# Softmax denominators: per-block row sums moved from ones-matmuls to VectorE/GpSimd accumulation, with one ones-matmul per head and query chunk

A Trainium2 kernel in raw Bass, reviewed for correctness before it was run.

## The reference

~~~python
import numpy as np
import jax
import jax.numpy as jnp
def _softmax(x, axis=-1):
    return jax.nn.softmax(x, axis=axis)
def _gelu(x):
    return jax.nn.gelu(x, approximate=True)
def _silu(x):
    return jax.nn.silu(x)
def _sigmoid(x):
    return jax.nn.sigmoid(x)
def _layernorm(x, axis=-1, eps=1e-05):
    m = jnp.mean(x, axis=axis, keepdims=True)
    v = jnp.var(x, axis=axis, keepdims=True)
    return (x - m) / jnp.sqrt(v + eps)
def _scatter_add(tgt, idx, src, axis=0):
    return tgt.at[idx].add(src)
def _segment_sum(src, seg, n):
    return jax.ops.segment_sum(src, seg, n)
kernel_name = 'mk_prb_d2_jaxref_r4_923ec0'
def setup_inputs(seed: int=0):
    np.random.seed(seed)
    _w = jnp.asarray
    def _L0_attn_setup():
        import jax, jax.numpy as jnp
        import numpy as np
        B, T, D, H = (2, 512, 512, 16)
        DH = D // H
        ROPE_BASE = 10000.0
        def _rope(x, cos, sin):
            x0 = x[..., 0::2]
            x1 = x[..., 1::2]
            r0 = cos * x0 - sin * x1
            r1 = sin * x0 + cos * x1
            return jnp.stack((r0, r1), axis=-1).reshape(x.shape)
        key = jax.random.key(seed)
        ks = jax.random.split(key, 5)
        s = D ** (-0.5)
        return {'X': jax.random.normal(ks[0], (B, T, D), dtype=jnp.float32), 'Wq': jax.random.normal(ks[1], (D, D), dtype=jnp.float32) * s, 'Wk': jax.random.normal(ks[2], (D, D), dtype=jnp.float32) * s, 'Wv': jax.random.normal(ks[3], (D, D), dtype=jnp.float32) * s, 'Wo': jax.random.normal(ks[4], (D, D), dtype=jnp.float32) * s}
    _L0_attn_in = _L0_attn_setup()
    def _L0_ffn_setup():
        import jax, jax.numpy as jnp
        import numpy as np
        DIM_IN = 512
        DIM_HIDDEN = 2048
        key = jax.random.key(seed)
        k_x, k_g, k_u, k_d = jax.random.split(key, 4)
        s_in = 1.0 / np.sqrt(DIM_IN)
        s_hid = 1.0 / np.sqrt(DIM_HIDDEN)
        x = jax.random.normal(k_x, (4, 512, DIM_IN), dtype=jnp.float32)
        w_gate = jax.random.uniform(k_g, (DIM_HIDDEN, DIM_IN), jnp.float32, -s_in, s_in)
        w_up = jax.random.uniform(k_u, (DIM_HIDDEN, DIM_IN), jnp.float32, -s_in, s_in)
        w_down = jax.random.uniform(k_d, (DIM_IN, DIM_HIDDEN), jnp.float32, -s_hid, s_hid)
        return {'x': x, 'w_gate': w_gate, 'w_up': w_up, 'w_down': w_down}
    _L0_ffn_in = _L0_ffn_setup()
    def _L1_attn_setup():
        import jax, jax.numpy as jnp
        import numpy as np
        D_MODEL = 512
        N_HEADS = 16
        HEAD_DIM = D_MODEL // N_HEADS
        BATCH = 2
        SEQ = 512
        def apply_rope(x):
            b, h, t, d = x.shape
            half = d // 2
            pos = jnp.arange(t, dtype=x.dtype)[:, None]
            inv_freq = 1.0 / 10000.0 ** (jnp.arange(half, dtype=x.dtype) / half)
            angles = pos * inv_freq[None, :]
            sin = jnp.sin(angles)[None, None]
            cos = jnp.cos(angles)[None, None]
            x1, x2 = (x[..., :half], x[..., half:])
            return jnp.concatenate([x1 * cos - x2 * sin, x1 * sin + x2 * cos], axis=-1)
        key = jax.random.key(seed)
        ks = jax.random.split(key, 5)
        scale = 1.0 / np.sqrt(D_MODEL)
        x = jax.random.normal(ks[0], (BATCH, SEQ, D_MODEL), dtype=jnp.float32)
        Wq = jax.random.normal(ks[1], (D_MODEL, D_MODEL), dtype=jnp.float32) * scale
        Wk = jax.random.normal(ks[2], (D_MODEL, D_MODEL), dtype=jnp.float32) * scale
        Wv = jax.random.normal(ks[3], (D_MODEL, D_MODEL), dtype=jnp.float32) * scale
        Wo = jax.random.normal(ks[4], (D_MODEL, D_MODEL), dtype=jnp.float32) * scale
        return {'x': x, 'Wq': Wq, 'Wk': Wk, 'Wv': Wv, 'Wo': Wo}
    _L1_attn_in = _L1_attn_setup()
    def _L1_ffn_setup():
        import jax, jax.numpy as jnp
        import numpy as np
        HIDDEN = 512
        INTER = 1408
        B, S = (2, 512)
        def _ternary(key, shape):
            return jax.random.randint(key, shape, -1, 2).astype(jnp.float32)
        key = jax.random.key(seed)
        ks = jax.random.split(key, 7)
        x = jax.random.normal(ks[0], (B, S, HIDDEN), dtype=jnp.float32)
        gate_w = _ternary(ks[1], (INTER, HIDDEN))
        up_w = _ternary(ks[2], (INTER, HIDDEN))
        down_w = _ternary(ks[3], (HIDDEN, INTER))
        gate_s = jax.random.uniform(ks[4], (INTER,), minval=0.01, maxval=0.1, dtype=jnp.float32)
        up_s = jax.random.uniform(ks[5], (INTER,), minval=0.01, maxval=0.1, dtype=jnp.float32)
        down_s = jax.random.uniform(ks[6], (HIDDEN,), minval=0.01, maxval=0.1, dtype=jnp.float32)
        return {'x': x, 'gate_w': gate_w, 'up_w': up_w, 'down_w': down_w, 'gate_s': gate_s, 'up_s': up_s, 'down_s': down_s}
    _L1_ffn_in = _L1_ffn_setup()
    _d = {'L0_attn_X': _L0_attn_in['X'], 'L0_attn_Wq': _L0_attn_in['Wq'], 'L0_attn_Wk': _L0_attn_in['Wk'], 'L0_attn_Wv': _L0_attn_in['Wv'], 'L0_attn_Wo': _L0_attn_in['Wo'], 'L0_ffn_w_gate': _L0_ffn_in['w_gate'], 'L0_ffn_w_up': _L0_ffn_in['w_up'], 'L0_ffn_w_down': _L0_ffn_in['w_down'], 'L1_attn_Wq': _L1_attn_in['Wq'], 'L1_attn_Wk': _L1_attn_in['Wk'], 'L1_attn_Wv': _L1_attn_in['Wv'], 'L1_attn_Wo': _L1_attn_in['Wo'], 'L1_ffn_gate_w': _L1_ffn_in['gate_w'], 'L1_ffn_up_w': _L1_ffn_in['up_w'], 'L1_ffn_down_w': _L1_ffn_in['down_w'], 'L1_ffn_gate_s': _L1_ffn_in['gate_s'], 'L1_ffn_up_s': _L1_ffn_in['up_s'], 'L1_ffn_down_s': _L1_ffn_in['down_s']}
    _x0 = _d['L0_attn_X']
    _d['L0_attn_X'] = jax.random.normal(jax.random.fold_in(jax.random.key(seed), 1), (2, 1024, 512), dtype=_x0.dtype)
    del _x0
    return _d
def reference(L0_attn_X, L0_attn_Wq, L0_attn_Wk, L0_attn_Wv, L0_attn_Wo, L0_ffn_w_gate, L0_ffn_w_up, L0_ffn_w_down, L1_attn_Wq, L1_attn_Wk, L1_attn_Wv, L1_attn_Wo, L1_ffn_gate_w, L1_ffn_up_w, L1_ffn_down_w, L1_ffn_gate_s, L1_ffn_up_s, L1_ffn_down_s):
    def _L0_attn_ref(X, Wq, Wk, Wv, Wo):
        import jax, jax.numpy as jnp
        import numpy as np
        B, T, D, H = (2, 512, 512, 16)
        DH = D // H
        ROPE_BASE = 10000.0
        def _rope(x, cos, sin):
            x0 = x[..., 0::2]
            x1 = x[..., 1::2]
            r0 = cos * x0 - sin * x1
            r1 = sin * x0 + cos * x1
            return jnp.stack((r0, r1), axis=-1).reshape(x.shape)
        b, t, d = X.shape
        Q = X @ Wq.T
        K = X @ Wk.T
        V = X @ Wv.T
        Qh = Q.reshape(b, t, H, DH).transpose(0, 2, 1, 3)
        Kh = K.reshape(b, t, H, DH).transpose(0, 2, 1, 3)
        Vh = V.reshape(b, t, H, DH).transpose(0, 2, 1, 3)
        theta = ROPE_BASE ** (-2.0 * jnp.arange(DH // 2, dtype=jnp.float32) / DH)
        angles = jnp.arange(t, dtype=jnp.float32)[:, None] * theta[None, :]
        cos = jnp.cos(angles).astype(X.dtype)
        sin = jnp.sin(angles).astype(X.dtype)
        Qr = _rope(Qh, cos, sin)
        Kr = _rope(Kh, cos, sin)
        scores = jnp.einsum('bhqd,bhkd->bhqk', Qr, Kr) * DH ** (-0.5)
        causal = jnp.triu(jnp.ones((t, t), dtype=bool), 1)
        scores = jnp.where(causal, jnp.finfo(scores.dtype).min, scores)
        pattern = jax.nn.softmax(scores, axis=-1)
        heads = jnp.einsum('bhqk,bhkd->bqhd', pattern, Vh).reshape(b, t, d)
        return heads @ Wo.T
    def _L0_ffn_ref(x, w_gate, w_up, w_down):
        import jax, jax.numpy as jnp
        import numpy as np
        DIM_IN = 512
        DIM_HIDDEN = 2048
        gate = jnp.einsum('bsd,hd->bsh', x, w_gate)
        up = jnp.einsum('bsd,hd->bsh', x, w_up)
        gated = jax.nn.silu(gate) * up
        return jnp.einsum('bsh,dh->bsd', gated, w_down)
    def _L1_attn_ref(x, Wq, Wk, Wv, Wo):
        import jax, jax.numpy as jnp
        import numpy as np
        D_MODEL = 512
        N_HEADS = 16
        HEAD_DIM = D_MODEL // N_HEADS
        BATCH = 2
        SEQ = 512
        def apply_rope(x):
            b, h, t, d = x.shape
            half = d // 2
            pos = jnp.arange(t, dtype=x.dtype)[:, None]
            inv_freq = 1.0 / 10000.0 ** (jnp.arange(half, dtype=x.dtype) / half)
            angles = pos * inv_freq[None, :]
            sin = jnp.sin(angles)[None, None]
            cos = jnp.cos(angles)[None, None]
            x1, x2 = (x[..., :half], x[..., half:])
            return jnp.concatenate([x1 * cos - x2 * sin, x1 * sin + x2 * cos], axis=-1)
        b, t, _ = x.shape
        def proj(W):
            y = jnp.einsum('btd,ed->bte', x, W)
            return y.reshape(b, t, N_HEADS, HEAD_DIM).transpose(0, 2, 1, 3)
        q = apply_rope(proj(Wq))
        k = apply_rope(proj(Wk))
        v = proj(Wv)
        scores = jnp.einsum('bhqd,bhkd->bhqk', q, k) / np.sqrt(HEAD_DIM)
        causal = jnp.tril(jnp.ones((t, t), dtype=bool))
        scores = jnp.where(causal[None, None], scores, -jnp.inf)
        attn = jax.nn.softmax(scores, axis=-1)
        out = jnp.einsum('bhqk,bhkd->bhqd', attn, v)
        out = out.transpose(0, 2, 1, 3).reshape(b, t, D_MODEL)
        return jnp.einsum('btd,ed->bte', out, Wo)
    def _L1_ffn_ref(x, gate_w, up_w, down_w, gate_s, up_s, down_s):
        import jax, jax.numpy as jnp
        import numpy as np
        HIDDEN = 512
        INTER = 1408
        B, S = (2, 512)
        def _ternary(key, shape):
            return jax.random.randint(key, shape, -1, 2).astype(jnp.float32)
        b, s, h = x.shape
        xf = x.reshape(b * s, h)
        g = jnp.einsum('th,ih->ti', xf, gate_w) * gate_s
        u = jnp.einsum('th,ih->ti', xf, up_w) * up_s
        hdn = jax.nn.silu(g) * u
        out = jnp.einsum('ti,hi->th', hdn, down_w) * down_s
        return out.reshape(b, s, -1)
    x = L0_attn_X
    xn = _layernorm(x, axis=-1)
    x = x + _L0_attn_ref(xn, L0_attn_Wq, L0_attn_Wk, L0_attn_Wv, L0_attn_Wo) + _L0_ffn_ref(xn, L0_ffn_w_gate, L0_ffn_w_up, L0_ffn_w_down)
    xn = _layernorm(x, axis=-1)
    x = x + _L1_attn_ref(xn, L1_attn_Wq, L1_attn_Wk, L1_attn_Wv, L1_attn_Wo) + _L1_ffn_ref(xn, L1_ffn_gate_w, L1_ffn_up_w, L1_ffn_down_w, L1_ffn_gate_s, L1_ffn_up_s, L1_ffn_down_s)
    return x
_drawn_inputs = setup_inputs
def setup_inputs(seed=0):
    import zlib
    import numpy as np
    out = dict(_drawn_inputs(seed))
    spreads = {}
    factors = {}
    for name, (base, spread) in spreads.items():
        noise = np.random.default_rng([zlib.crc32(name.encode()), seed]).standard_normal(out[name].shape)
        drawn = base * np.exp(spread * noise) if base else spread * noise
        out[name] = jnp.asarray(drawn.astype(out[name].dtype))
    for name, factor in factors.items():
        out[name] = (out[name] * factor).astype(out[name].dtype)
    return out
~~~

## The kernel before

This version passed the check below.

Parts that the change does not touch are left out, as marked.

~~~python
from contextlib import ExitStack
import concourse.bass as bass
from concourse import mybir
P = 128
B, T, D = 2, 1024, 512
H, DH = 16, 32
HG = P // DH
NG = H // HG
KC = D // P
RT = T // P
W = 512
NC = T // W
TPC = W // P
F0, F1 = 2048, 1408
CH = (F0 // P, F1 // P)
PAIRS = (2, 1)
EPS = 1e-5
SCALE = float(DH) ** -0.5
MASKED = -1e38
STACK = 3 * DH
SHIFT = STACK + 2
F32, F32R, BF16 = mybir.dt.float32, mybir.dt.float32r, mybir.dt.bfloat16
ALU = mybir.AluOpType
ACT = mybir.ActivationFunctionType
AX = mybir.AxisListType
NAT = [(qb, part, (min(qb + 1, TPC) if part == 0 else qb + 1 - TPC) * P)
       for qb in range(RT) for part in range(1 + (qb >= TPC))]
SETS = [(c, kb) for c in range(NC) for kb in range(TPC * (c + 1))]
GU_PARTS = 3
def mlp(layer, sizes):
    out, downs = [], []
    for j, nfc in enumerate(sizes):
        for blk in range(NC):
            for fc in range(nfc):
                last = blk == NC - 1 and fc == nfc - 1
                out += [[("part", "gate", j, blk, fc, k)] for k in range(GU_PARTS - 1)]
                out.append([("gate", j, blk, fc, nfc)] + [("w", "G")] * last)
                out, downs = out + downs, []
                out += [[("part", "up", j, blk, fc, k)] for k in range(GU_PARTS - 1)]
                out.append([("up", j, blk, fc, nfc), ("gated", j, blk, fc, nfc)] + [("w", "U")] * last)
            for i in range(TPC):
                downs.append([("down", j, blk, i, nfc), ("add_down", j, blk, i, nfc)])
            if blk == NC - 1:
                downs[-1].append(("w", "D"))
    return out + downs
def natural():
    return [[("nat", h, u)] for h in range(HG) for u in range(len(NAT))]
def weighted():
    st = [[[("st", 0, h) for h in two] for two in ((0, 1), (2, 3))]]
    for i in range(1, len(SETS) + 1):
        scores = [("st", i, h) for h in range(HG)] if i < len(SETS) else []
        now = [scores[:2] + [("pv", i - 1)], scores[2:] + [("sums", i - 1)]]
        c, kb = SETS[i - 1]
        if kb == TPC * (c + 1) - 1:
            now[-1].append(("heads", c))
        st.append(now)
    return st
def projections():
    proj = [[("proj", t)] + [("turn", t - 1)] * (t > 0) for t in range(2 * NC)]
    proj[-1].append(("turn", 2 * NC - 1))
    proj[0].insert(0, ("v_slice", 1))
    return proj
def output(c):
    return [[("wo", c, i), ("add_wo", c, i)] for i in range(TPC)]
def norms(layer, tiles, ahead=1):
    out = []
    for k, rt in enumerate(tiles):
        now = [("xn", layer, rt)] if k == 0 else []
        now += [("xn", layer, tiles[k + 1])] if k + 1 < len(tiles) else []
        out.append(now + [("norm", rt)])
    return out
FILL = {"turn0": (6, 26, 8, 4), "turn1": (4, 14, 4, 4), "tail0": (6, 26, 8, 14), "tail1": (6, 34, 8, 10)}
ENDS = ("rprpsxpxpxxwwwwD", "rprpsxpxpxxwwwwD")
SINGLES = {"turn0": (2, 2), "turn1": (2,), "tail0": (2, 2), "tail1": (2, 2, 1)}
def turn(layer, tail):
    name = ("turn", "tail")[tail] + str(layer)
    pieces = mlp(layer, SINGLES[name])
    a, b, c, d = FILL[name]
    e = len(pieces) - a - b - c - d
    take = iter(pieces)
    def some(k):
        return [next(take) for _ in range(k)]
    out = ([[("v_load", 1)]] if tail and layer == 0 else []) + some(a)
    nat = merged(natural(), some(b))
    if layer == 0:
        nat.insert(20, [("w", "A")])
        nat.append([("w", "O")])
    else:
        nat.insert(8, [("w", "O")])
# ... lines 90 to 123 left out
def opening(layer):
    out = []
    if layer == 0:
        out = [("v_load", 0), ("stats", 0, 0), ("v_weights", 0)]
        out += [x for piece in norms(0, range(TPC)) for x in piece] + [("keep", 0)]
    proj = [("proj", t) for t in range(2 * NC)]
    values = [("values", rt) for rt in range(RT)]
    later = norms(layer, range(TPC, RT))
    out += [("stats", layer, 1), proj[0]] + values[:2]
    for k in range(TPC):
        out += later[k] + values[k + 2:k + 3] * (k < 2)
    out += [("keep", 1)] * (layer == 0)
    out += [("turn", 0), proj[1], values[4], ("turn", 1), proj[2], values[5], values[6], ("turn", 2), proj[3], values[7], ("turn", 3)]
    for k, x in enumerate(out):
        if x[0] == "values":
            out[k] = x + (max(0, sum(y[0] == "norm" and y[1] >= TPC for y in out[:k]) - max(0, x[1] + 1 - TPC)),)
    return out + [("v_slice", 0)]
ADDS = {
    "v_load": {"d_wv": 16},
    "v_weights": {"d_rope": 16, "v_wv": 1, "g_wv": 1},
    "stats": {"v_chain": 2 * TPC + 5, "v_var": 1, "a_std": 1},
    "keep": {"a_keep": 1},
    "x_next": {"d_x0": 16, "d_x1": 16},
    "xn": {"v_xn": 1},
    "norm": {"p_xt": 1, "a_xh": 1, "v_dfree": 1},
    "values": {"p_v": 1, "a_val": 1},
    "v_slice": {"d_v": 16},
    "proj": {"p_proj": 1, "v_cos": 1, "v_swap": 1, "g_sin": 1},
    "turn": {"v_rope": 1, "a_rh": 1, "g_rl": 1},
    "nat": {"p_nat": 1, "v_max": 1},
    "shift": {"v_chain": 2, "v_m": 1, "p_shift": 1, "v_shift": 1, "d_shift": 32},
    "st": {"p_st": 1, "a_exp": 1},
    "pv": {},
    "sums": {"p_pv": 1},
    "heads": {"a_heads": 1},
    "recip": {"v_recip": 1},
    "scaled": {"v_heads": 1, "a_ah": 1, "g_al": 1},
    "wo": {"p_wo": 1},
    "add_wo": {"v_dfree": 1},
    "part": {},
    "gate": {"p_gate": 1, "a_tanh": 1},
    "up": {"p_up": 1},
    "gated": {"v_gate": 1, "v_h": 1, "a_hh": 1, "g_hl": 1},
    "down": {"p_down": 1},
    "add_down": {"v_dfree": 1},
    "w": {"a_hi": 1, "g_lo": 1},
    "store": {},
}
STACKS = 3 * 16
SLOTS = {"open0": "", "turn0": "A0 G1 U0 O1 D0 G1 U0 D1", "tail0": "A0 G1 U0 O1 D0 G1 U0 D1",
         "open1": "", "turn1": "O1 A0 G0 U1 D0", "tail1": "O1 A0 G1 U0 D1 G0 U1 D0 G1 U0 D1"}
SPLITS_OPEN = "ADGU"
SEMS = sorted({x for a in ADDS.values() for x in a} | {"raw0", "g_ds", "raw1", "d_x0", "d_x1", "d_out"} | {f"d_stack{h}" for h in range(HG)})
CREDIT = {s: 0 if s[0] == "d" or s[:3] == "raw" else 1 for s in SEMS}
CREDIT.update(v_dfree=2, g_hl=2, d_out=16)
class Count:
    def __init__(self):
        self.n = dict(CREDIT)
        self.n["a_hi"] += len(SPLITS_OPEN)
        self.n["g_lo"] += len(SPLITS_OPEN)
        for s_ in ("raw0", "d_x0", "d_x1"):
            self.n[s_] += 16 if s_ == "raw0" else 0
# ... lines 186 to 224 left out
REGIONS = []
for _l in (0, 1):
    REGIONS += [(f"open{_l}", opening(_l), 1), (f"turn{_l}", turn(_l, False), NG - 1), (f"tail{_l}", turn(_l, True), 1)]
LAYER = {region: int(region[-1]) for region, _, _ in REGIONS}
MLP_STEP = {"turn0": 2 * PAIRS[0], "turn1": 2 * PAIRS[1]}
# ... lines 230 to 254 left out
SIZES_OF = tuple(SINGLES[f"turn{_l}"] * (NG - 1) + SINGLES[f"tail{_l}"] for _l in (0, 1))
PLAN, SCALED = plan_loads()
def last_splits(region):
# ... lines 258 to 265 left out
    if i == 0:
        ways.append(list(SPLITS_OPEN))
    ways = ["".join(x[0] for x in w_) for w_ in ways]
    return {k: min(len(w_) - 1 - w_.rfind(k) if k in w_ else 0 for w_ in ways) for k in "AOGUD"}
PER_BATCH = total(REGIONS)
def two_layers(nc, x, wqk, wo, wv, wgate, wup, wdown, rope, scales, down_s, out):
    ctx = ExitStack()
    with ctx:
        def sb(name, shape, dt=F32):
            return ctx.enter_context(nc.sbuf_tensor(name, shape, dt))
        def bank(name):
            return ctx.enter_context(nc.psum_tensor(name, [P, W], F32))
        sem = {s: ctx.enter_context(nc.semaphore(s)) for s in SEMS}
        s_const = ctx.enter_context(nc.semaphore("s_const"))
        d_const = ctx.enter_context(nc.semaphore("d_const"))
        s_vconst = ctx.enter_context(nc.semaphore("s_vconst"))
        xres = sb("xres", [P, RT, D])
        xh, xl = sb("xh", [P, KC, T], F32R), sb("xl", [P, KC, T], F32R)
        val = sb("val", [P, RT, D])
        vh = sb("vh", [P, RT, P])
        raw = sb("raw", [P, 2, 2 * W])
        wqkh, wqkl = sb("wqkh", [P, 2, KC, P], F32R), sb("wqkl", [P, 2, KC, P], F32R)
        woh, wol = sb("woh", [P, D], F32R), sb("wol", [P, D], F32R)
        wgh, wgl = sb("wgh", [P, 2, KC, P], F32R), sb("wgl", [P, 2, KC, P], F32R)
        wuh, wul = sb("wuh", [P, 2, KC, P], F32R), sb("wul", [P, 2, KC, P], F32R)
        wdh, wdl = sb("wdh", [P, 2, D], F32R), sb("wdl", [P, 2, D], F32R)
        QS, KS = sb("QS", [P, HG, T], F32R), sb("KS", [P, HG, T], F32R)
        wvh = QS[:, 0:2, :].rearrange("p a (b n) -> p (a b) n", n=D)
        wvl = QS[:, 2:4, :].rearrange("p a (b n) -> p (a b) n", n=D)
        swapped = sb("swapped", [P, 2, W])
        trig = sb("trig", [P, 2, T])
        wv_raw = trig[:, :, :].rearrange("p a (b n) -> p (a b) n", n=D)
        pr = sb("pr", [P, 8, W])
        flat_h = [pr[:, 2 * NC * k:2 * NC * k + NC, :].rearrange("p c n -> p (c n)") for k in range(2)]
        flat_l = [pr[:, 2 * NC * k + NC:2 * NC * (k + 1), :].rearrange("p c n -> p (c n)") for k in range(2)]
        xn = sb("xn", [P, 2, D])
        heads, denom = sb("heads", [P, W]), sb("denom", [P, W])
        ah, al = sb("ah", [P, W], F32R), sb("al", [P, W], F32R)
        tt = sb("tt", [P, 2, W])
        hh, hl = sb("hh", [P, 2, W], F32R), sb("hl", [P, 2, W], F32R)
        ds = sb("ds", [P, D])
        ident = sb("ident", [P, P])
        ident_b = sb("ident_b", [P, P], BF16)
        mask_q, mask_k = sb("mask_q", [P, P], BF16), sb("mask_k", [P, P], BF16)
        ones = sb("ones", [P, DH])
        mp = sb("mp", [P, HG * RT, 2])
        mx = sb("mx", [P, HG * RT])
        mm = sb("mm", [P, P // (HG * RT), HG * RT])
        mt = sb("mt", [2 * HG * RT, P], F32R)
        stat6 = sb("stat6", [P, RT, 6])
        mv = sb("mv", [P, RT, 2])
        st = sb("st", [P, NC, 6, TPC])
        sc = sb("sc", [P, CH[1], 2])
        half_gs, both_s = sb("half_gs", [P, CH[1]]), sb("both_s", [P, CH[1]])
        S = [bank("S0"), bank("S1")]
        G, U = bank("G"), bank("U")
        Dk = [bank("D0"), bank("D1")]
        O, E = bank("O"), bank("E")
        NB = S + [O, E]
        SPLIT_TO = {"A": (wqkh, wqkl), "O": (woh, wol), "G": (wgh, wgl), "U": (wuh, wul), "D": (wdh, wdl)}
        SIZE = {"A": 2 * W, "O": W, "G": 2 * W, "U": 2 * W, "D": 2 * W}
        FREED_BY = {"A": "p_proj", "O": "p_wo", "G": "p_gate", "U": "p_up", "D": "p_down"}
        def flat(t):
            return t[:, :] if len(t.shape) == 2 else t[:, :, :].rearrange("p a b -> p (a b)") \
                if len(t.shape) == 3 else t[:, :, :, :].rearrange("p a b c -> p (a b c)")
        FIRST = {"A": raw[:, 0, :], "D": tt[:, :, :].rearrange("p a b -> p (a b)"),
                 "G": pr[:, 4:6, :].rearrange("p a b -> p (a b)"), "U": pr[:, 6:8, :].rearrange("p a b -> p (a b)")}
        d_first = {k: ctx.enter_context(nc.semaphore(f"d_first_{k}")) for k in SPLITS_OPEN[1:]}
        def load(sp, kind, at, dst, done):
            dst = dst[:, 0:SIZE[kind]]
            if kind in "AO":
                src = (wqk if kind == "A" else wo)[bass.ds(at, 1), :, :].rearrange("a p n -> p (a n)")
            else:
                src = {"G": wgate, "U": wup, "D": wdown}[kind][bass.ds(at, 2), :, :].rearrange("a p n -> p a n")
                dst = dst.rearrange("p (a n) -> p a n", a=2)
            sp.dma_start(dst, src).then_inc(sem[done] if done else d_first[kind], 16)
        def walk(eng, part):
            with eng.Fori(0, B) as b:
                n = Count()
                n.eng, n.b = eng, b
                n.loops.append((b, PER_BATCH))
                n.part = part
                for region, steps, times in REGIONS:
# ... lines 349 to 353 left out
                    if times == 1:
                        walk_steps(n, steps)
                        continue
                    start = dict(n.n)
                    with eng.Fori(0, times) as g:
                        per = total([(region, steps, 1)])
                        n.loops.append((g, per))
                        n.bases = {}
                        n.turns = n.turns_w = g
                        walk_steps(n, steps)
                        n.loops.pop()
                    for k in start:
                        n.n[k] = start[k] + times * (n.n[k] - start[k])
        def walk_steps(n, steps):
            for s in steps:
                if s[0] in n.part:
                    n.part[s[0]](n, *s[1:])
                n.did(s, n.region)
                if s[0] == "w":
                    n.w_ready[s[1]] = n.n["g_lo"]
        def chunk(n, j, fc):
            at = n.turns * (2 * PAIRS[1]) + (2 * j + fc)
            return bass.ds(at, 1)
        def proj_bank(n, t):
            return S[t % 2] if n.region[:4] == "open" else NB[t]
        block = ctx.enter_context(nc.Block())
        @block.sync
        def _(sp):
            for s in SEMS:
                if CREDIT[s]:
                    sp.sem_inc(sem[s], CREDIT[s])
            sp.dma_start(sc[:, :, :], scales).then_inc(d_const, 16)
            sp.dma_start(ds[:, :], down_s).then_inc(d_const, 16)
            load(sp, "A", 0, raw[:, 0, :], "raw0")
            for kind in SPLITS_OPEN[1:]:
                load(sp, kind, 0, FIRST[kind], None)
            for c in range(NC):
                sp.dma_start(val[:, c * TPC:(c + 1) * TPC, :], x[0, c * W:(c + 1) * W, :].rearrange("(t p) d -> p t d", p=P)) \
                    .then_inc(sem[f"d_x{c}"], 16)
# ... lines 393 to 395 left out
            def v_load(n, layer):
                sp.wait_ge(sem["g_rl"], n("g_rl"))
                sp.dma_start(wv_raw, wv[layer].rearrange("p (c n) -> p c n", c=KC)).then_inc(sem["d_wv"], 16)
            def v_weights(n, layer):
                sp.wait_ge(sem["g_wv"], n("g_wv", 1))
                sp.dma_start(trig[:, :, :], rope[layer]).then_inc(sem["d_rope"], 16)
# ... lines 402 to 409 left out
            def v_slice(n, ahead):
                sp.wait_ge(sem["p_pv"], n("p_pv"))
                sp.wait_ge(sem["a_val"], n("a_val"))
                sp.dma_start(vh[:, :, :], val[:, :, bass.ds((n.turns + ahead) * P, P)]).then_inc(sem["d_v"], 16)
            def turn_(n, t):
                if t % NC < NC - 1:
                    return
# ... lines 417 to 421 left out
                for h in range(HG):
                    for r, src in enumerate(flats):
                        sp.dma_start((KS, QS)[qk][r * DH:(r + 1) * DH, h, :].bitcast(F32),
                                     src[qk][h * DH:(h + 1) * DH, :]).then_inc(sem[f"d_stack{h}"], 16)
            def shift(n):
                sp.wait_ge(sem["v_shift"], n("v_shift", 1))
                for k in range(2):
                    sp.dma_start(QS[STACK + k:STACK + k + 1, :, :].rearrange("o h (q n) -> o (h q) n", n=P).bitcast(F32),
                                 mt[k * HG * RT:(k + 1) * HG * RT, :].bitcast(F32)).then_inc(sem["d_shift"], 16)
            def w(n, kind):
                slot, nxt, at = PLAN[n.region][n.split]
# ... lines 433 to 444 left out
        def _(act):
            def stats(n, layer, c):
                act.wait_ge(sem["v_var"], n("v_var", 1))
                act.activation(st[:, c, 1, :], st[:, c, 0, :], ACT.Sqrt).then_inc(sem["a_std"], 1)
            def keep(n, c):
                act.wait_ge(sem[f"d_x{c}"], n(f"d_x{c}", 16))
                act.wait_ge(sem["d_out"], n("d_out"))
                act.copy(xres[:, c * TPC:(c + 1) * TPC, :], val[:, c * TPC:(c + 1) * TPC, :]) \
                    .then_inc(sem["a_keep"], 1)
            def norm(n, rt):
                act.wait_ge(sem["p_xt"], n("p_xt", 1))
                act.copy(xh[:, :, rt * P:(rt + 1) * P], Dk[n.dk()][:, :].rearrange("p (c n) -> p c n", c=KC)) \
                    .then_inc(sem["a_xh"], 1)
            def values(n, rt, behind):
                act.wait_ge(sem["p_v"], n("p_v", 1))
                if n.layer == 0 and rt % TPC == 0:
                    act.wait_ge(sem["a_keep"], n("a_keep"))
                act.copy(val[:, rt, :], (O, E)[rt % 2][:, :]).then_inc(sem["a_val"], 1)
            def other_bank(n, *_):
                n.dk()
            def turn_(n, t):
                act.wait_ge(sem["v_rope"], n("v_rope", 1))
                cols = slice((t % NC) * W, (t % NC + 1) * W)
                act.copy(flat_h[t // NC][:, cols].bitcast(F32R), flat_l[t // NC][:, cols]).then_inc(sem["a_rh"], 1)
            def st_(n, i, h):
                c, kb = SETS[i]
                skip = max(0, kb - TPC * c) * P
                act.wait_ge(sem["p_st"], n("p_st", 1))
                act.wait_ge(sem["p_pv"], n("p_pv"))
                act.activation(pr[:, (i * HG + h) % 8, skip:W], S[h % 2][:, skip:W], ACT.Exp, scale=SCALE) \
                    .then_inc(sem["a_exp"], 1)
            def heads_(n, c):
                act.wait_ge(sem["p_pv"], n("p_pv"))
                act.wait_ge(sem["g_al"], n("g_al"))
                act.copy(heads[:, :], O[:, :])
                act.copy(denom[:, :], E[:, :]).then_inc(sem["a_heads"], 1)
            def scaled(n, c):
                act.wait_ge(sem["v_heads"], n("v_heads", 1))
                act.wait_ge(sem["p_wo"], n("p_wo"))
                act.copy(ah[:, :], heads[:, :]).then_inc(sem["a_ah"], 1)
            def gate(n, j, blk, fc, nfc):
                act.wait_ge(sem["p_gate"], n("p_gate", 1))
                act.wait_ge(sem["g_hl"], n("g_hl", -1))
                par = (blk * nfc + fc) % 2
                act.activation(tt[:, par, :], G[:, :], ACT.Tanh,
                               scale=half_gs[:, chunk(n, j, fc)] if n.layer else 0.5).then_inc(sem["a_tanh"], 1)
            def gated(n, j, blk, fc, nfc):
                act.wait_ge(sem["v_h"], n("v_h", 1))
                act.wait_ge(sem["p_down"], n("p_down"))
# ... lines 494 to 510 left out
        def _(pool):
            pool.wait_ge(d_const, 32)
            pool.memset(ident[:, :], 1.0).then_inc(s_const, 1)
            pool.memset(ident_b[:, :], 1.0).then_inc(s_const, 1)
            pool.memset(mask_q[:, :], 0.0).then_inc(s_const, 1)
            pool.memset(mask_k[:, :], 0.0).then_inc(s_const, 1)
            pool.wait_ge(s_const, 4)
            for t in (ident, ident_b):
                pool.affine_select(out=t[:, :], in_=t[:, :], pattern=[[1, P]], compare_op=ALU.is_equal, fill=0.0,
# ... lines 520 to 527 left out
            for i, kind in enumerate(SPLITS_OPEN):
                pool.wait_ge(sem["a_hi"], CREDIT["a_hi"] + i + 1)
                low(kind, FIRST[kind]).then_inc(sem["g_lo"], 1)
            def v_weights(n, layer):
                pool.wait_ge(sem["v_wv"], n("v_wv", 1))
                pool.tensor_tensor(wvl, wv_raw, wvh.bitcast(F32), ALU.subtract).then_inc(sem["g_wv"], 1)
            def w(n, kind):
                slot = PLAN[n.region][n.split][0]
                if SCALED[n.region, n.split]:
                    pool.wait_ge(sem[f"raw{slot}"], n(f"raw{slot}", 16))
                    for fc in range(2):
                        half = raw[:, slot, fc * D:(fc + 1) * D]
                        ins = pool.tensor_tensor(half, half, ds[:, :], ALU.mult)
                    ins.then_inc(sem["g_ds"], 1)
                pool.wait_ge(sem["a_hi"], n("a_hi", 1))
                low(kind, raw[:, slot, :]).then_inc(sem["g_lo"], 1)
            def gated(n, j, blk, fc, nfc):
                pool.wait_ge(sem["a_hh"], n("a_hh", 1))
                pool.tensor_tensor(hl[:, fc, :], tt[:, (blk * nfc + fc) % 2, :], hh[:, fc, :].bitcast(F32), ALU.subtract) \
                    .then_inc(sem["g_hl"], 1)
            def proj(n, t):
                pool.wait_ge(sem["v_swap"], n("v_swap", 1))
                sw = swapped[:, t % 2, :]
                pool.tensor_tensor(sw, sw, trig[:, 1, (t % NC) * W:(t % NC + 1) * W], ALU.mult).then_inc(sem["g_sin"], 1)
            def turn_(n, t):
                pool.wait_ge(sem["a_rh"], n("a_rh", 1))
                cols = slice((t % NC) * W, (t % NC + 1) * W)
                lo = flat_l[t // NC][:, cols]
                pool.tensor_tensor(lo.bitcast(F32R), lo, flat_h[t // NC][:, cols], ALU.subtract).then_inc(sem["g_rl"], 1)
            def scaled(n, c):
                pool.wait_ge(sem["a_ah"], n("a_ah", 1))
                pool.tensor_tensor(al[:, :], heads[:, :], ah[:, :].bitcast(F32), ALU.subtract).then_inc(sem["g_al"], 1)
            walk(pool, dict(v_weights=v_weights, w=w, gated=gated, proj=proj, turn=turn_, scaled=scaled))
        @block.vector
        def _(dve):
            dve.memset(ones[:, :], 1.0)
            dve.memset(mp[:, :, :], -3e38)
            dve.memset(mm[:, :, :], 0.0)
            dve.memset(KS[STACK:P, :, :].bitcast(F32), 1.0)
            dve.wait_ge(d_const, 32)
            dve.tensor_scalar(half_gs[:, :], sc[:, :, 0], 0.5, None, ALU.mult).then_inc(s_vconst, 1)
            dve.wait_ge(s_vconst, 1)
            dve.tensor_tensor(both_s[:, :], half_gs[:, :], sc[:, :, 1], ALU.mult).then_inc(s_vconst, 1)
            dve.wait_ge(s_vconst, 2)
            def linker(n):
                k = [0]
                def link(ins, ordered=True):
                    k[0] += 1
                    ins.then_inc(sem["v_chain"], 1)
                    if ordered:
                        dve.wait_ge(sem["v_chain"], n("v_chain", k[0]))
                return link
            def v_weights(n, layer):
                dve.wait_ge(sem["d_wv"], n("d_wv"))
                dve.wait_ge(sem["p_st"], n("p_st"))
                dve.tensor_copy(wvh, wv_raw).then_inc(sem["v_wv"], 1)
            def stats(n, layer, c):
                link = linker(n)
                if layer == 0:
# ... lines 587 to 594 left out
                for rt in tiles:
                    link(dve.bn_aggr(mv[:, rt, :], stat6[:, rt, :]), rt == tiles[-1])
                dve.tensor_scalar(t[:, 0, :], mv[:, tiles[0]:tiles[-1] + 1, 1], EPS, None, ALU.add).then_inc(sem["v_var"], 1)
                dve.wait_ge(sem["v_var"], n("v_var", 1))
                dve.wait_ge(sem["a_std"], n("a_std", 1))
# ... lines 600 to 603 left out
                link(dve.tensor_scalar(t[:, 5, :], t[:, 3, :], 2.0, None, ALU.mult))
            def xn_(n, layer, rt):
                dve.wait_ge(sem["p_xt"], n("p_xt", -1 if rt % TPC > 1 else 0))
                dve.tensor_scalar(xn[:, rt % 2, :], (xres if layer else val)[:, rt, :], mv[:, rt, 0:1],
                                  st[:, rt // TPC, 5, rt % TPC:rt % TPC + 1], ALU.subtract, ALU.mult).then_inc(sem["v_xn"], 1)
            def norm(n, rt):
                dve.wait_ge(sem["a_xh"], n("a_xh", 1))
                dve.tensor_tensor(xl[:, :, rt * P:(rt + 1) * P],
                                  Dk[n.dk()][:, :].rearrange("p (c n) -> p c n", c=KC),
                                  xh[:, :, rt * P:(rt + 1) * P].bitcast(F32), ALU.subtract) \
                    .then_inc(sem["v_dfree"], 1)
            def proj(n, t):
                cols = slice((t % NC) * W, (t % NC + 1) * W)
                if t == 0:
# ... lines 618 to 622 left out
                dve.stream_shuffle(swapped[:, t % 2, :], src[:, :], [i ^ 1 for i in range(32)]).then_inc(sem["v_swap"], 1)
            def turn_(n, t):
                turned = flat_l[t // NC][:, (t % NC) * W:(t % NC + 1) * W]
                ahead = -1 if n.region[:4] == "turn" and t < 2 * NC - 1 else 0
                dve.wait_ge(sem["v_cos"], n("v_cos", ahead))
                dve.wait_ge(sem["g_sin"], n("g_sin", ahead))
                dve.tensor_tensor(turned, turned, swapped[:, t % 2, :], ALU.add).then_inc(sem["v_rope"], 1)
            def nat(n, h, u):
                qb, part, w_ = NAT[u]
                dve.wait_ge(sem["p_nat"], n("p_nat", 1))
                dve.tensor_reduce(mp[:, h * RT + qb, part:part + 1], NB[(h * len(NAT) + u) % 4][:, 0:w_], AX.X, ALU.max) \
                    .then_inc(sem["v_max"], 1)
            def shift(n):
                link = linker(n)
                dve.wait_ge(sem["v_max"], n("v_max"))
                link(dve.tensor_reduce(mx[:, :], mp[:, :, :], AX.X, ALU.max))
                link(dve.tensor_scalar(mm[:, 0, :].bitcast(F32R), mx[:, :], -1.0, None, ALU.mult))
                dve.scalar_tensor_tensor(mm[:, 1, :], mx[:, :], -1.0, mm[:, 0, :], ALU.mult, ALU.subtract) \
                    .then_inc(sem["v_m"], 1)
                dve.wait_ge(sem["p_shift"], n("p_shift", 1))
                dve.tensor_copy(mt[:, :], E[0:2 * HG * RT, 0:P]).then_inc(sem["v_shift"], 1)
            def recip(n, c, k):
                dve.wait_ge(sem["a_heads"], n("a_heads"))
                half = slice(k * W // 2, (k + 1) * W // 2)
                dve.reciprocal(denom[:, half], denom[:, half]).then_inc(sem["v_recip"], 1)
            def scaled(n, c):
                dve.wait_ge(sem["v_recip"], n("v_recip"))
                dve.tensor_tensor(heads[:, :], heads[:, :], denom[:, :], ALU.mult).then_inc(sem["v_heads"], 1)
            def add(n, done, rt):
                dve.wait_ge(sem[done], n(done))
                dve.wait_ge(sem["v_dfree"], n("v_dfree"))
                d = Dk[n.dk()]
                dve.tensor_tensor(xres[:, rt, :], d[:, :], xres[:, rt, :], ALU.add).then_inc(sem["v_dfree"], 1)
            def add_wo(n, c, i):
                add(n, "p_wo", c * TPC + i)
            def add_down(n, j, blk, i, nfc):
                add(n, "p_down", blk * TPC + i)
            def gated(n, j, blk, fc, nfc):
                t = tt[:, (blk * nfc + fc) % 2, :]
                dve.wait_ge(sem["a_tanh"], n("a_tanh"))
                dve.scalar_tensor_tensor(t, t, 1.0, G[:, :], ALU.add, ALU.mult).then_inc(sem["v_gate"], 1)
                dve.wait_ge(sem["v_gate"], n("v_gate", 1))
                dve.wait_ge(sem["p_up"], n("p_up"))
                dve.scalar_tensor_tensor(t, t, both_s[:, chunk(n, j, fc)] if n.layer else 0.5, U[:, :],
                                         ALU.mult, ALU.mult).then_inc(sem["v_h"], 1)
            walk(dve, dict(v_weights=v_weights, stats=stats, xn=xn_, norm=norm, proj=proj, turn=turn_, nat=nat, shift=shift,
                           recip=recip, scaled=scaled, add_wo=add_wo, add_down=add_down, gated=gated))
        @block.tensor
        def _(pe):
            pe.wait_ge(s_const, 8)
            pe.wait_ge(s_vconst, 2)
            def three(dst, terms, k=0, parts=1):
                seq = [m for (ah_, al_), (bh, bl) in terms for m in ((ah_, bh), (ah_, bl), (al_, bh))]
                size = len(seq) // parts
                for i in range(k * size, (k + 1) * size):
                    a, b_ = seq[i]
                    ins = pe.matmul(dst, a, b_, start=i == 0, stop=i == len(seq) - 1)
                return ins
            def norm(n, rt):
                pe.wait_ge(sem["v_xn"], n("v_xn", -1 if rt % TPC < TPC - 1 else 0))
                pe.wait_ge(sem["v_dfree"], n("v_dfree", -1))
                d = Dk[n.dk()]
                for c in range(KC):
                    ins = pe.transpose(d[:, c * P:(c + 1) * P], xn[:, rt % 2, c * P:(c + 1) * P], ident[:, :])
                ins.then_inc(sem["p_xt"], 1)
            def values(n, rt, behind):
                if rt == 0:
                    pe.wait_ge(sem["g_wv"], n("g_wv"))
                pe.wait_ge(sem["v_dfree"], n("v_dfree", -behind))
                if rt < 2:
                    pe.wait_ge(sem["a_heads"], n("a_heads"))
# ... lines 694 to 696 left out
                three((O, E)[rt % 2][:, :], [((xh[:, c, rows], xl[:, c, rows]), (wvh[:, c, :], wvl[:, c, :]))
                                             for c in range(KC)]).then_inc(sem["p_v"], 1)
            def proj(n, t):
                if t == 0:
                    pe.wait_ge(sem["g_lo"], n.ready("A"))
                if n.region[:4] == "open":
                    pe.wait_ge(sem["v_dfree"], n("v_dfree"))
                if t < 2:
                    pe.wait_ge(sem["a_exp"], n("a_exp"))
                else:
                    if n.region[:4] == "open":
# ... lines 708 to 712 left out
                three(proj_bank(n, t)[:, :], [((wqkh[:, qk, c, :], wqkl[:, qk, c, :]), (xh[:, c, cols], xl[:, c, cols]))
                                       for c in range(KC)]).then_inc(sem["p_proj"], 1)
            def nat(n, h, u):
                if u == 0:
                    pe.wait_ge(sem[f"d_stack{h}"], n(f"d_stack{h}"))
# ... lines 718 to 730 left out
                if masked:
                    ins = pe.matmul(s[:, diag:diag + P], ident_b[:, :], mask_q[:, :], start=False, stop=True)
                ins.then_inc(sem["p_nat"], 1)
            def shift(n):
                pe.wait_ge(sem["v_m"], n("v_m", 1))
                pe.transpose(E[:, 0:P], mm[:, :, :].rearrange("p a b -> p (a b)"), ident[:, :]) \
                    .then_inc(sem["p_shift"], 1)
            def st_(n, i, h):
                c, kb = SETS[i]
                if i == 0 and h == 0:
                    pe.wait_ge(sem["d_shift"], n("d_shift"))
                skip = max(0, kb - TPC * c) * P
                first = min(skip, W - 2 * P)
                if i or h >= 2:
                    pe.wait_ge(sem["a_exp"], n("a_exp", -1))
                masked = kb >= TPC * c
                s = S[h % 2]
                ins = pe.matmul(s[:, first:W], KS[0:SHIFT, h, kb * P:(kb + 1) * P],
                                QS[0:SHIFT, h, c * W + first:(c + 1) * W], start=True, stop=not masked)
                if masked:
                    ins = pe.matmul(s[:, skip:skip + P], ident_b[:, :], mask_k[:, :], start=False, stop=True)
                ins.then_inc(sem["p_st"], 1)
            def pv(n, i):
                c, kb = SETS[i]
                skip = max(0, kb - TPC * c) * P
                if i == 0:
                    pe.wait_ge(sem["d_v"], n("d_v"))
                if kb == 0:
                    pe.wait_ge(sem["a_heads"], n("a_heads"))
                pe.wait_ge(sem["a_exp"], n("a_exp", -2 if i < len(SETS) - 1 else 0))
                for h in range(HG):
                    pe.matmul(O[h * DH:(h + 1) * DH, skip:W], vh[:, kb, h * DH:(h + 1) * DH],
                              pr[:, (i * HG + h) % 8, skip:W], start=kb == 0, stop=kb == TPC * (c + 1) - 1)
            def sums(n, i):
                c, kb = SETS[i]
                skip = max(0, kb - TPC * c) * P
                for h in range(HG):
                    ins = pe.matmul(E[h * DH:(h + 1) * DH, skip:W], ones[:, :], pr[:, (i * HG + h) % 8, skip:W],
                                    start=kb == 0, stop=kb == TPC * (c + 1) - 1)
                ins.then_inc(sem["p_pv"], 1)
            def wo_(n, c, i):
                if c == 0 and i == 0:
                    pe.wait_ge(sem["g_lo"], n.ready("O"))
                if i == 0:
                    pe.wait_ge(sem["g_al"], n("g_al"))
                pe.wait_ge(sem["v_dfree"], n("v_dfree", -1))
                rows = slice(i * P, (i + 1) * P)
                three(Dk[n.dk()][:, :], [((ah[:, rows], al[:, rows]), (woh[:, :], wol[:, :]))]) \
                    .then_inc(sem["p_wo"], 1)
            def gate_up(n, kind, j, blk, fc, k):
                wh, wl, dst, w_kind, free = {"gate": (wgh, wgl, G, "G", "v_gate"), "up": (wuh, wul, U, "U", "v_h")}[kind]
                if k == 0 and blk == 0 and fc == 0:
                    pe.wait_ge(sem["g_lo"], n.ready(w_kind))
                if k == 0:
                    pe.wait_ge(sem[free], n(free))
# ... lines 786 to 807 left out
def kernel(**inputs):
# ... lines 809 to 839 left out
    args = [nc.dram_tensor(k, v.shape, mybir.dt.from_np(v.dtype), kind="ExternalInput").ap()
            for k, v in arrays.items()]
    args.append(nc.dram_tensor("out_dram", (B, T, D), F32, kind="ExternalOutput").ap())
# ... lines 843 to 845 left out
~~~

## The change

The denominators used to cost four ones-matmuls per key block on TensorE. Now the exponentials of the first key block are written straight into four accumulators, `acc[h]`. VectorE adds the later blocks for heads 0 and 1 and GpSimd adds them for heads 2 and 3. One ones-matmul per head and chunk then reduces over partitions into `E`, with new semaphores `v_acc`, `g_acc` and `p_sum`, and `xn` reused as two of the accumulators.

~~~diff
--- before.py
+++ after.py
@@ -48,13 +48,13 @@
 def weighted():
     st = [[[("st", 0, h) for h in two] for two in ((0, 1), (2, 3))]]
     for i in range(1, len(SETS) + 1):
         scores = [("st", i, h) for h in range(HG)] if i < len(SETS) else []
-        now = [scores[:2] + [("pv", i - 1)], scores[2:] + [("sums", i - 1)]]
         c, kb = SETS[i - 1]
+        behind = [("pv", i - 1)] + [("acc", i - 1)] * (kb > 0)
         if kb == TPC * (c + 1) - 1:
-            now[-1].append(("heads", c))
-        st.append(now)
+            behind += [("sums", c), ("heads", c)]
+        st.append([scores[:2] + behind, scores[2:]])
     return st
 def projections():
     proj = [[("proj", t)] + [("turn", t - 1)] * (t > 0) for t in range(2 * NC)]
     proj[-1].append(("turn", 2 * NC - 1))
@@ -152,10 +152,11 @@
     "turn": {"v_rope": 1, "a_rh": 1, "g_rl": 1},
     "nat": {"p_nat": 1, "v_max": 1},
     "shift": {"v_chain": 2, "v_m": 1, "p_shift": 1, "v_shift": 1, "d_shift": 32},
     "st": {"p_st": 1, "a_exp": 1},
-    "pv": {},
-    "sums": {"p_pv": 1},
+    "pv": {"p_pv": 1},
+    "acc": {"v_acc": 1, "g_acc": 1},
+    "sums": {"p_sum": 1},
     "heads": {"a_heads": 1},
     "recip": {"v_recip": 1},
     "scaled": {"v_heads": 1, "a_ah": 1, "g_al": 1},
     "wo": {"p_wo": 1},
@@ -294,12 +295,14 @@
         wvl = QS[:, 2:4, :].rearrange("p a (b n) -> p (a b) n", n=D)
         swapped = sb("swapped", [P, 2, W])
         trig = sb("trig", [P, 2, T])
         wv_raw = trig[:, :, :].rearrange("p a (b n) -> p (a b) n", n=D)
+        xn = sb("xn", [P, 2, D])
         pr = sb("pr", [P, 8, W])
         flat_h = [pr[:, 2 * NC * k:2 * NC * k + NC, :].rearrange("p c n -> p (c n)") for k in range(2)]
         flat_l = [pr[:, 2 * NC * k + NC:2 * NC * (k + 1), :].rearrange("p c n -> p (c n)") for k in range(2)]
-        xn = sb("xn", [P, 2, D])
+        acc_more = sb("acc_more", [P, HG - 2, W])
+        acc = [xn[:, h, :] for h in range(2)] + [acc_more[:, h, :] for h in range(HG - 2)]
         heads, denom = sb("heads", [P, W]), sb("denom", [P, W])
         ah, al = sb("ah", [P, W], F32R), sb("al", [P, W], F32R)
         tt = sb("tt", [P, 2, W])
         hh, hl = sb("hh", [P, 2, W], F32R), sb("hl", [P, 2, W], F32R)
@@ -373,8 +376,19 @@
                     n.w_ready[s[1]] = n.n["g_lo"]
         def chunk(n, j, fc):
             at = n.turns * (2 * PAIRS[1]) + (2 * j + fc)
             return bass.ds(at, 1)
+        def exps(i, h):
+            return acc[h] if SETS[i][1] == 0 else pr[:, (i * HG + h) % 8, :]
+        def accumulate(eng, n, i, done, mine):
+            c, kb = SETS[i]
+            skip = max(0, kb - TPC * c) * P
+            eng.wait_ge(sem["a_exp"], n("a_exp", -2 if i < len(SETS) - 1 else 0))
+            eng.wait_ge(sem["p_pv"], n("p_pv", -1))
+            eng.wait_ge(sem[done], n(done))
+            for h in mine:
+                ins = eng.tensor_tensor(acc[h][:, skip:W], acc[h][:, skip:W], exps(i, h)[:, skip:W], ALU.add)
+            ins.then_inc(sem[done], 1)
         def proj_bank(n, t):
             return S[t % 2] if n.region[:4] == "open" else NB[t]
         block = ctx.enter_context(nc.Block())
         @block.sync
@@ -469,13 +483,18 @@
             def st_(n, i, h):
                 c, kb = SETS[i]
                 skip = max(0, kb - TPC * c) * P
                 act.wait_ge(sem["p_st"], n("p_st", 1))
-                act.wait_ge(sem["p_pv"], n("p_pv"))
-                act.activation(pr[:, (i * HG + h) % 8, skip:W], S[h % 2][:, skip:W], ACT.Exp, scale=SCALE) \
+                if kb == 0:
+                    act.wait_ge(sem["p_sum"], n("p_sum", 1 if c else 0))
+                else:
+                    act.wait_ge(sem["p_pv"], n("p_pv"))
+                    act.wait_ge(sem["v_acc"], n("v_acc"))
+                    act.wait_ge(sem["g_acc"], n("g_acc"))
+                act.activation(exps(i, h)[:, skip:W], S[h % 2][:, skip:W], ACT.Exp, scale=SCALE) \
                     .then_inc(sem["a_exp"], 1)
             def heads_(n, c):
-                act.wait_ge(sem["p_pv"], n("p_pv"))
+                act.wait_ge(sem["p_sum"], n("p_sum"))
                 act.wait_ge(sem["g_al"], n("g_al"))
                 act.copy(heads[:, :], O[:, :])
                 act.copy(denom[:, :], E[:, :]).then_inc(sem["a_heads"], 1)
             def scaled(n, c):
@@ -556,9 +575,11 @@
                 pool.tensor_tensor(lo.bitcast(F32R), lo, flat_h[t // NC][:, cols], ALU.subtract).then_inc(sem["g_rl"], 1)
             def scaled(n, c):
                 pool.wait_ge(sem["a_ah"], n("a_ah", 1))
                 pool.tensor_tensor(al[:, :], heads[:, :], ah[:, :].bitcast(F32), ALU.subtract).then_inc(sem["g_al"], 1)
-            walk(pool, dict(v_weights=v_weights, w=w, gated=gated, proj=proj, turn=turn_, scaled=scaled))
+            def acc_(n, i):
+                accumulate(pool, n, i, "g_acc", range(2, HG))
+            walk(pool, dict(acc=acc_, v_weights=v_weights, w=w, gated=gated, proj=proj, turn=turn_, scaled=scaled))
         @block.vector
         def _(dve):
             dve.memset(ones[:, :], 1.0)
             dve.memset(mp[:, :, :], -3e38)
@@ -640,8 +661,10 @@
                 dve.scalar_tensor_tensor(mm[:, 1, :], mx[:, :], -1.0, mm[:, 0, :], ALU.mult, ALU.subtract) \
                     .then_inc(sem["v_m"], 1)
                 dve.wait_ge(sem["p_shift"], n("p_shift", 1))
                 dve.tensor_copy(mt[:, :], E[0:2 * HG * RT, 0:P]).then_inc(sem["v_shift"], 1)
+            def acc_(n, i):
+                accumulate(dve, n, i, "v_acc", range(2))
             def recip(n, c, k):
                 dve.wait_ge(sem["a_heads"], n("a_heads"))
                 half = slice(k * W // 2, (k + 1) * W // 2)
                 dve.reciprocal(denom[:, half], denom[:, half]).then_inc(sem["v_recip"], 1)
@@ -664,9 +687,9 @@
                 dve.wait_ge(sem["v_gate"], n("v_gate", 1))
                 dve.wait_ge(sem["p_up"], n("p_up"))
                 dve.scalar_tensor_tensor(t, t, both_s[:, chunk(n, j, fc)] if n.layer else 0.5, U[:, :],
                                          ALU.mult, ALU.mult).then_inc(sem["v_h"], 1)
-            walk(dve, dict(v_weights=v_weights, stats=stats, xn=xn_, norm=norm, proj=proj, turn=turn_, nat=nat, shift=shift,
+            walk(dve, dict(acc=acc_, v_weights=v_weights, stats=stats, xn=xn_, norm=norm, proj=proj, turn=turn_, nat=nat, shift=shift,
                            recip=recip, scaled=scaled, add_wo=add_wo, add_down=add_down, gated=gated))
         @block.tensor
         def _(pe):
             pe.wait_ge(s_const, 8)
@@ -758,17 +781,17 @@
                 if kb == 0:
                     pe.wait_ge(sem["a_heads"], n("a_heads"))
                 pe.wait_ge(sem["a_exp"], n("a_exp", -2 if i < len(SETS) - 1 else 0))
                 for h in range(HG):
-                    pe.matmul(O[h * DH:(h + 1) * DH, skip:W], vh[:, kb, h * DH:(h + 1) * DH],
-                              pr[:, (i * HG + h) % 8, skip:W], start=kb == 0, stop=kb == TPC * (c + 1) - 1)
-            def sums(n, i):
-                c, kb = SETS[i]
-                skip = max(0, kb - TPC * c) * P
+                    ins = pe.matmul(O[h * DH:(h + 1) * DH, skip:W], vh[:, kb, h * DH:(h + 1) * DH],
+                                    exps(i, h)[:, skip:W], start=kb == 0, stop=kb == TPC * (c + 1) - 1)
+                ins.then_inc(sem["p_pv"], 1)
+            def sums(n, c):
+                pe.wait_ge(sem["v_acc"], n("v_acc"))
+                pe.wait_ge(sem["g_acc"], n("g_acc"))
                 for h in range(HG):
-                    ins = pe.matmul(E[h * DH:(h + 1) * DH, skip:W], ones[:, :], pr[:, (i * HG + h) % 8, skip:W],
-                                    start=kb == 0, stop=kb == TPC * (c + 1) - 1)
-                ins.then_inc(sem["p_pv"], 1)
+                    ins = pe.matmul(E[h * DH:(h + 1) * DH, :], ones[:, :], acc[h], start=True, stop=True)
+                ins.then_inc(sem["p_sum"], 1)
             def wo_(n, c, i):
                 if c == 0 and i == 0:
                     pe.wait_ge(sem["g_lo"], n.ready("O"))
                 if i == 0:
~~~

## The check

The check is the build for the chip, then a run in the instruction-level simulator with its race detector on. The run must end, and the outputs must be finite and agree with the reference within bounds. The ways it can end:

A. it passes
B. a data race: two accesses to the same memory (SBUF, PSUM or DRAM) that nothing orders, a PSUM bank conflict among them
C. a semaphore race: a wait that different increments can meet, or an increment or clear that is not ordered with a wait and can change what the wait sees
D. deadlock or hang: instructions wait on each other for ever, whether the build finds the cycle, the simulator stops, or the run times out
E. NaN or inf turns up in an output or on the way
F. wrong values: finite, but they differ from the reference by more than the check allows
G. a read of memory that was never written or still holds another tile's data, or an access out of bounds
H. the build refuses the kernel: no space, an operand or instruction that the hardware rules do not allow, or a check of the builder such as low-precision accumulation
I. the chip stops the program with an error

## The review, before the run

**Method.** `walk_steps` calls a step's function and then `n.did(...)`. So `n(s)` counts every step listed earlier, and `n(s, 1)` names one further increment. Counts include the credit of 1, as `self.n = dict(CREDIT)` shows.

**Least trusted: the new wait in ACT `st_`.** It reads `act.wait_ge(sem["p_sum"], n("p_sum", 1 if c else 0))` and runs for every head when `kb == 0`. `SETS` has chunk 0 at i = 0..3 and chunk 1 at i = 4..11. The steps around i = 4 come from `st.append([scores[:2] + behind, scores[2:]])`:

st(4,0), st(4,1), pv(3), acc(3), sums(0), heads(0), st(4,2), st(4,3).

In the first group of the first batch:
- At st(4,0) and st(4,1), `sums(0)` is not yet counted, so `n("p_sum")` is 1 and the wait is ≥ 2. That is `sums(0)`, as intended. PE can reach it: `pv(3)` and `acc(3)` wait on `a_exp` with -2, which needs only exps through (3,3).
- At st(4,2), `sums(0)` is already counted, so `n("p_sum")` is 2 and the wait becomes ≥ 3. The third unit is `sums(1)`, which follows set 11.

ACT is in order, so it stops there after 18 exps with `a_exp` at 19. PE can issue st(4,2) and st(4,3), whose `n("a_exp", -1)` needs only exps (4,0) and (4,1). At st(5,0) it waits for 21 - 1 = 20, which is exp (4,2). If an earlier interleaved MLP step needs a later ACT result, PE stops there instead. Either way `sums(1)` is never reached, and ACT and PE wait on each other. The offset is right only for h < 2.

The omitted part of `turn` interleaves these pieces with MLP work. In the list as `weighted()` builds it, `sums(0)` stands before st(4,2) and st(4,3).

**Other places checked**
- `pr` reuse: exp(i) overwrites set i-2. ACT waits on `p_pv`, `v_acc` and `g_acc`, which at st(i,0) cover pv(i-2) and acc(i-2). Safe.
- First addition: acc(1) writes `acc`, which pv(0) reads as `exps(0, h)`. `n("p_pv", -1)` covers pv(0). Safe.
- `accumulate` reads exps through (i,3). The -2 removes st(i+1,0) and st(i+1,1), and the last set uses 0. Safe.
- Engine split: DVE owns h 0 and 1, GpSimd owns h 2 and 3. Each waits on its own previous increment, and `sums` waits on both.
- `acc` across chunks: st(4,0) and st(4,1) wait for the reader `sums(0)`. The protection is right there, and too strong for h ≥ 2.
- `xn` as accumulator: the opening's transposes finish before ACT's `p_xt` waits. Later `xn` writes should follow DVE's `recip`, which waits on `a_heads`, hence `p_sum`.
- `E`: `heads_` now waits on `p_sum`, and pv at `kb == 0` waits on `a_heads` before chunk 1. The four `sums` matmuls write separate 32-partition slices with `start=True, stop=True`. The Trainium skill's PSUM page measures zero regions per bank and quadrant, so they do not clear one another.
- `vh`: `v_slice` waits on `p_pv`, now incremented by the last pv matmul. Good.
- Uninitialised data: kb = 0 has `skip` 0, so the full width of `acc` is written before additions. Diagonal blocks add only `skip:W`, matching the old sums.
- Space: `acc_more` adds 4 KiB per partition, about 205 KiB in total by the declarations. The skill's SBUF page gives about 208 KiB usable. Tight, but it fits.
- Numerics: fp32 additions of exponentials, then an fp32 ones-matmul. No concern.

Chances: A 4%, B 3%, C 1%, D 88%, E 0.5%, F 1%, G 0.5%, H 1.5%, I 0.5%.

Forecast: D.

## The result

The version deadlocked.

~~~text
DeadlockException: Deadlock detected!
simulate(): machine quiescent with 9 timeline(s) still parked — deadlock:
  core 0 I-17310: parked on DeviceAcquire { device: Engine { engine: PE, component: WAIT_STAGE }, role: OTHER, parts: DeviceParts { mask: 65535, mode: 0 } }
  core 0 I-17310: parked on SemWait { wait: SyncWait { sync_type: semaphore, id: 101, ant_name: Some("a_exp"), wait_mode: sem_ge_reg, wait_value: None, wait_reg: Some("PE_tmp_17307") }, receive_overhead_ns: 29 }
  core 0 I-1889: parked on SemWait { wait: SyncWait { sync_type: semaphore, id: 137, ant_name: Some("p_sum"), wait_mode: sem_ge_reg, wait_value: None, wait_reg: Some("Activation_tmp_1886") }, receive_overhead_ns: 8 }
  core 0 I-23441: parked on SemWait { wait: SyncWait { sync_type: semaphore, id: 126, ant_name: Some("g_lo"), wait_mode: sem_ge_reg, wait_value: None, wait_reg: Some("SP_tmp_284") }, receive_overhead_ns: 0 }
  core 0 I-23626: parked on DeviceAcquire { device: Engine { engine: Activation, component: WAIT_STAGE }, role: OTHER, parts: DeviceParts { mask: 65535, mode: 0 } }
  core 0 I-24517: parked on DeviceAcquire { device: Engine { engine: Pool, component: WAIT_STAGE }, role: OTHER, parts: DeviceParts { mask: 65535, mode: 0 } }
  core 0 I-24870: parked on SemWait { wait: SyncWait { sync_type: semaphore, id: 101, ant_name: Some("a_exp"), wait_mode: sem_ge_reg, wait_value: None, wait_reg: Some("DVE_tmp_11061") }, receive_overhead_ns: 11 }
  core 0 I-25652: parked on DeviceAcquire { device: Engine { engine: PE, component: WAIT_STAGE }, role: OTHER, parts: DeviceParts { mask: 65535, mode: 0 } }
  core 0 I-8222: parked on SemWait { wait: SyncWait { sync_type: semaphore, id: 103, ant_name: Some("a_hh"), wait_mode: sem_ge_reg, wait_value: None, wait_reg: Some("Pool_tmp_8219") }, receive_overhead_ns: 35 }
  Core 0: ACT waits for PE, PE waits for ACT.
  The program has branches, so an instruction said to be still to come may never run.
  Core 0: ACT is stuck at I-1889 (Activation, kernel.py:493): p_sum (Sem137) is 2 and must be >= 3. PE I-17272 (Matmult, kernel.py:792) adds 1 on each pass of its loop, and PE is stuck in that loop at I-17310; 7 more instructions would add to it.
  Core 0: PE is stuck at I-17310 (Matmult, kernel.py:771): a_exp (Sem101) is 19 and must be >= 20. ACT I-1292 (Activation, kernel.py:493) adds 1 on each pass of its loop, and ACT is stuck in that loop at I-1889; 191 more instructions would add to it.
[cut]
~~~

## The repair

A later version passed the same check. Against the failing version:

~~~diff
--- before.py
+++ after.py
@@ -479,19 +479,19 @@
             def turn_(n, t):
                 act.wait_ge(sem["v_rope"], n("v_rope", 1))
                 cols = slice((t % NC) * W, (t % NC + 1) * W)
                 act.copy(flat_h[t // NC][:, cols].bitcast(F32R), flat_l[t // NC][:, cols]).then_inc(sem["a_rh"], 1)
             def st_(n, i, h):
                 c, kb = SETS[i]
                 skip = max(0, kb - TPC * c) * P
                 act.wait_ge(sem["p_st"], n("p_st", 1))
                 if kb == 0:
-                    act.wait_ge(sem["p_sum"], n("p_sum", 1 if c else 0))
+                    act.wait_ge(sem["p_sum"], n("p_sum", 1 if c and h < 2 else 0))
                 else:
                     act.wait_ge(sem["p_pv"], n("p_pv"))
                     act.wait_ge(sem["v_acc"], n("v_acc"))
                     act.wait_ge(sem["g_acc"], n("g_acc"))
                 act.activation(exps(i, h)[:, skip:W], S[h % 2][:, skip:W], ACT.Exp, scale=SCALE) \
                     .then_inc(sem["a_exp"], 1)
             def heads_(n, c):
                 act.wait_ge(sem["p_sum"], n("p_sum"))
                 act.wait_ge(sem["g_al"], n("g_al"))
~~~

## Why

**The lines.** Two edits meet badly. `weighted()` now builds `st.append([scores[:2] + behind, scores[2:]])`, so on the last key block of chunk 0 `sums` stands between heads 0-1 and heads 2-3 of the next set. ACT's `st_` gained `act.wait_ge(sem["p_sum"], n("p_sum", 1 if c else 0))`, which uses the same offset for all four heads.

**The order of steps.** `SETS` gives chunk 0 the sets 0 to 3 and chunk 1 the sets 4 to 11. Around set 4 the listed order is st(4,0), st(4,1), pv(3), acc(3), sums(0), heads(0), st(4,2), st(4,3). Then come st(5,0) and the rest of chunk 1, and after the exps of set 11 comes `sums(1)`. `n(...)` counts the steps listed earlier, starting from a credit of 1.

**The arithmetic.**
- At st(4,0) and st(4,1), `sums(0)` is still ahead in the list. The count is 1, and 1 + 1 = 2 names `sums(0)`. This is correct.
- At st(4,2), `sums(0)` is already counted. The count is 2, and 2 + 1 = 3 names `sums(1)`.

The tool shows this wait at kernel.py:493, the activation in `st_`: "p_sum (Sem137) is 2 and must be >= 3".

**How the cycle closes.** ACT runs its steps in order and has issued 16 + 2 exps, so `a_exp` is 1 + 18 = 19. These values are those of the first pass of the `turn0` loop in the first batch.

PE, in its own order, runs `sums(0)`, then st(4,2) and st(4,3), whose waits come to at most 20 - 1 = 19. At st(5,0) it waits for 21 - 1 = 20. The tool agrees: at line 771, the first matmul of PE's `st_`, "a_exp (Sem101) is 19 and must be >= 20".

The 20th unit is the exp of st(4,2), where ACT stands. The third unit of `p_sum` is `sums(1)`, which PE lists after st(5,0). Each engine waits for a later instruction of the other. The tool's summary, as far as it is printed, blames only ACT and PE. The parked waits of SP, Pool and DVE are not traced here.

**The repair.** The whole change is `1 if c and h < 2 else 0`. For heads 2 and 3 the wait becomes `n("p_sum")` = 2, which `sums(0)` meets. ACT's own `heads(0)` has already waited for that value.

This cures the fault. `sums(0)` still finishes reading `acc[2]` and `acc[3]` before the new exps overwrite them, so no needed ordering is given up, and the later version passed with the race detector on. For heads 0 and 1 nothing changes.

**Lines not involved.** In the `else` branch heads 2-3 now wait for pv(i-1), which has become the step that increments `p_pv`, and for acc(i-1) where that step exists. Those waits have offset 0, so they name only steps already listed. They may cost overlap (not run), but they close no cycle.

**Not settled.** The middle of `turn` is left out. That the interleaved work did not stop PE before st(5,0) rests on the tool's line, not on a reading of that code.

## On a chip

Yes, the kernel would hang: the impossible wait follows from semaphore counts alone, not from timing or from the checker. The Trainium skill's page on debugging hangs names an unsatisfiable set of semaphore waits as a cause of hangs and an execution timeout as what the host sees. No chip run is shown.

## The review in hindsight

The review was right in letter and cause. The deciding step was to write out the steps around set 4 and evaluate `n("p_sum", 1 if c else 0)` separately for the heads before and after `sums(0)`. That gave 2 and then 3. It predicted `a_exp` at 19 and PE waiting at st(5,0) for 20, and the tool printed both numbers.

It left open whether PE might stop earlier in interleaved MLP work, which the omitted lines did not settle. The tool placed the stop at st(5,0).

One gap is small. For `pr` reuse it gives the cover at st(i,0) only. It does not say that the heads 2-3 waits in the `else` branch now also cover pv(i-1) and, where it exists, acc(i-1), the harmless twin of the fault.

## What to carry to other kernels

When wait values are computed from the position in a step list, moving a producer step in the list changes the meaning of each wait on its semaphore that it moves across. Evaluate the wait with numbers for each consumer on either side of the producer. A "+1" meant for that producer is right only before it in the list or within its own step; after it, the same expression asks for the increment that follows, here one a whole chunk later. A wait with offset 0 names only steps already listed, so a move like this can make it stricter without pointing it at a future step.
